# A change to a kernel

A Trainium2 kernel in raw Bass. Each change is traced through the code before it is run; then its result is given, and at the end why.

## The inputs

From the reference program:

~~~python
kernel_name = 'mk_adj_resnorm_d1_adj_r2_b901a1'
_drawn_inputs = setup_inputs
def setup_inputs(seed: int=0):
    np.random.seed(seed)
    _w = jnp.asarray
    def _rec_inputs():
        import jax
        import jax.numpy as jnp
        _gk = jax.random.key(seed)
        x = -1.394e-06 + 0.9999 * jax.random.normal(jax.random.fold_in(_gk, 1), (4096, 256), jnp.float32)
        _a = jax.random.bernoulli(jax.random.fold_in(_gk, 2), 0.000488281, (4096, 4096))
        _a = jnp.logical_or(_a, jnp.eye(4096, dtype=bool))
        adj = _a
        return (x, adj)
    x, adj = _rec_inputs()
    def _L0_gnn_setup():
        import jax, jax.numpy as jnp
        import numpy as np
        import math
        N = 4096
        D_IN = 256
        LOCAL_D = 256
        GLOBAL_D = 256
        key = jax.random.key(seed)
        ks = jax.random.split(key, 16)
        s = 1.0 / math.sqrt(D_IN)
        adj = jax.random.bernoulli(ks[0], 0.01, (N, N))
        adj = adj | jnp.eye(N, dtype=bool)
        return {'adj_matrix': adj, 'x': jax.random.normal(ks[1], (N, D_IN), jnp.float32), 'masked_x': jax.random.normal(ks[2], (N, D_IN), jnp.float32), 'Wlq': jax.random.normal(ks[3], (D_IN, LOCAL_D), jnp.float32) * s, 'Wlk': jax.random.normal(ks[4], (D_IN, LOCAL_D), jnp.float32) * s, 'Wlv': jax.random.normal(ks[5], (D_IN, D_IN), jnp.float32) * s, 'blv': jax.random.normal(ks[6], (D_IN,), jnp.float32) * 0.01, 'Wgq': jax.random.normal(ks[7], (D_IN, GLOBAL_D), jnp.float32) * s, 'Wgk': jax.random.normal(ks[8], (D_IN, GLOBAL_D), jnp.float32) * s, 'Wgv': jax.random.normal(ks[9], (D_IN, D_IN), jnp.float32) * s, 'bgv': jax.random.normal(ks[10], (D_IN,), jnp.float32) * 0.01, 'Wes': jax.random.normal(ks[11], (D_IN, 1), jnp.float32) * s, 'Wev': jax.random.normal(ks[12], (D_IN, D_IN), jnp.float32) * s, 'bev': jax.random.normal(ks[13], (D_IN,), jnp.float32) * 0.01}
    _L0_gnn_all = _L0_gnn_setup()
    _L0_gnn_in = {k: v for k, v in _L0_gnn_all.items() if k in ('masked_x', 'Wlq', 'Wlk', 'Wlv', 'blv', 'Wgq', 'Wgk', 'Wgv', 'bgv', 'Wes', 'Wev', 'bev')}
    del _L0_gnn_all
    return {'x': x, 'adj': adj, 'L0_gnn_masked_x': _L0_gnn_in['masked_x'], 'L0_gnn_Wlq': _L0_gnn_in['Wlq'], 'L0_gnn_Wlk': _L0_gnn_in['Wlk'], 'L0_gnn_Wlv': _L0_gnn_in['Wlv'], 'L0_gnn_blv': _L0_gnn_in['blv'], 'L0_gnn_Wgq': _L0_gnn_in['Wgq'], 'L0_gnn_Wgk': _L0_gnn_in['Wgk'], 'L0_gnn_Wgv': _L0_gnn_in['Wgv'], 'L0_gnn_bgv': _L0_gnn_in['bgv'], 'L0_gnn_Wes': _L0_gnn_in['Wes'], 'L0_gnn_Wev': _L0_gnn_in['Wev'], 'L0_gnn_bev': _L0_gnn_in['bev']}
def setup_inputs(seed=0):
    import zlib
    import numpy as np
    out = dict(_drawn_inputs(seed))
    spreads = {}
    factors = {'L0_gnn_blv': 8.0,
     'L0_gnn_Wgq': 8.0,
     'L0_gnn_Wgk': 8.0,
     'L0_gnn_Wgv': 24.336,
     'L0_gnn_bgv': 33.996,
     'L0_gnn_bev': 33.413}
    for name, (base, spread) in spreads.items():
        noise = np.random.default_rng([zlib.crc32(name.encode()), seed]).standard_normal(out[name].shape)
        drawn = base * np.exp(spread * noise) if base else spread * noise
        out[name] = jnp.asarray(drawn.astype(out[name].dtype))
    for name, factor in factors.items():
        out[name] = (out[name] * factor).astype(out[name].dtype)
    return out
~~~

## The kernel

This version passes the check below. Parts that the changes do not touch are left out, as marked.

~~~python
import numpy as np
import concourse.bass as bass
from concourse import mybir
from contextlib import ExitStack
F32 = mybir.dt.float32
F16 = mybir.dt.float16
I32 = mybir.dt.int32
U32 = mybir.dt.uint32
U16 = mybir.dt.uint16
U8 = mybir.dt.uint8
ALU = mybir.AluOpType
ACT = mybir.ActivationFunctionType
AX = mybir.AxisListType
N = 4096
D = 256
P = 128
H = D // P
TILES = N // P
GROUP = 512
GROUPS = N // GROUP
CHUNKS = GROUP // P
MASKED = -1000000000.0
UNLISTED = -1.0e30
SURE = 9.0e8
SCALE = 1.0 / 16.0
EPS = 1e-05
G = 8
NG = TILES // G
PAIRS = TILES // 2
WORDS = 256
SLOTS = 16
LEVELS = 2
LISTED = GROUP - P
LC = LISTED // P
CENTRE = 2048.0
EXPONENT = 0x7F800000
STEPS_OF_GROUP = 53
AHEAD = 4
ROWS = 8
def build(nc, x, adj, masked_x, Wlq, Wlk, Wlv, blv, Wgq, Wgk, Wgv, bgv, Wes, Wev, bev, out):
    ctx = ExitStack()
    with ctx:
        def sb(name, shape, dt=F32):
            return ctx.enter_context(nc.sbuf_tensor(name, shape, dt))
        def sem(name):
            return ctx.enter_context(nc.semaphore(name))
        half = lambda a: a.rearrange("(h p) n -> p h n", p=P)
        rows = lambda a: a.rearrange("(t p) d -> p t d", p=P)
        halves = lambda a: a.rearrange("p (h k) -> p h k", h=H)
        one = lambda a: a.rearrange("p a d -> p (a d)")
        x_all = sb("x_all", [P, TILES, D])
# ... lines 52 to 58 left out
        xT = [sb(f"xT{i}", [P, H, GROUP]) for i in range(2)]
        wT = {k: halves(v) for k, v in (("wlq", xT[0][:, 0, :]), ("wlk", xT[0][:, 1, :]), ("wgq", xT[1][:, 0, :]))}
        A = sb("A", [P, H, D])
        wevx = sb("wevx", [P, H, D + 2])
# ... lines 63 to 67 left out
        ident = sb("ident", [P, P])
        verdict = sb("verdict", [P, 4])
        general_i = sb("general_i", [P, 1], I32)
        before = sb("before", [P, P])
        ones = sb("ones", [P, P])
        mean_sq = sb("mean_sq", [P, P])
        eps_col = sb("eps_col", [P, 1])
        power = sb("power", [P, 1])
        word_row = sb("word_row", [P, WORDS])
# ... lines 77 to 79 left out
        zero_blk = sb("zero_blk", [P, P // 4], U32)
        xbarB = sb("xbarB", [P, H, P])
        gKT = sb("gKT", [P, H])
        adj_p = [sb(f"adj_p{i}", [P, 2, N], U8) for i in range(2)]
        or1 = sb("or1", [P, 2, 512], U32)
# ... lines 85 to 104 left out
        R = sb("R", [P, G, SLOTS + 2], F16)
# ... lines 106 to 111 left out
        carve = area[:, :, :].rearrange("p h n -> p (h n)")
        m_row = [carve[:, i * D:(i + 1) * D] for i in range(ROWS)]
        x_own = [carve[:, (ROWS + i) * D:(ROWS + i + 1) * D] for i in range(ROWS)]
        x_list = [carve[:, (2 * ROWS + LC * i) * D:(2 * ROWS + LC * (i + 1)) * D].rearrange("p (c d) -> p c d", c=LC)
                  for i in range(AHEAD)]
        mT = sb("mT", [P, H, P])
        TT = [sb(f"TT{i}", [P, H * P]) for i in range(2)]
        idx_t = [sb(f"idx_t{i}", [P, LC], U32) for i in range(AHEAD)]
        E = [sb(f"E{i}", [P, D + 2]) for i in range(AHEAD)]
        em = [sb(f"em{i}", [P, 1]) for i in range(2)]
        bias = [sb(f"bias{i}", [P, GROUP]) for i in range(2)]
        S = [sb(f"S{i}", [P, GROUP]) for i in range(2)]
        PT = [sb(f"PT{i}", [P, CHUNKS, P]) for i in range(2)]
        stT = [sb(f"stT{i}", [3, P]) for i in range(2)]
        OT = [sb(f"OT{i}", [P, H, P]) for i in range(2)]
        mx = [sb(f"mx{i}", [P, 1]) for i in range(2)]
        negm = [sb(f"negm{i}", [P, 1]) for i in range(AHEAD)]
        st = [sb(f"st{i}", [P, 8]) for i in range(AHEAD)]
        acc = [sb(f"acc{i}", [P, D]) for i in range(2)]
# ... lines 131 to 137 left out
        bank = [ctx.enter_context(nc.psum_tensor(f"bank{i}", [P, 512], F32)) for i in range(8)]
        S_ = {}
        def s(name):
            if name not in S_:
                S_[name] = sem("s_" + name)
            return S_[name]
# ... lines 144 to 147 left out
        nW = 10 * 16
        def loaded(name, t, buf, of, dmas=1):
            return 16 * dmas // of * (t - buf) + 16 * dmas
        for n in ["adj", "out"]:
            for i in range(2):
                s(f"{n}{i}")
        for i in range(AHEAD):
            s(f"gath{i}")
        for i in range(ROWS):
            s(f"rows{i}")
        LEAD = 4
        LAG = 2
        def tile(t):
            return not isinstance(t, int) or 0 <= t < TILES
        def listed(g):
            return not isinstance(g, int) or g < NG
        def some_wait(n):
            return not isinstance(n, int) or n > 0
        def schedule(eng, step):
            for j in range(G):
                step(0, j - LEAD, j, (j + G - LEAD) % G)
            with eng.Fori(1, NG - 1) as g:
                for j in range(G):
                    step(g, G * g + (j - LEAD), j, (j + G - LEAD) % G)
            for j in range(G + LEAD + LAG):
                step(NG - 1, G * (NG - 1) - LEAD + j, j, (j + G - LEAD) % G)
        block_ctx = nc.Block()
        block = block_ctx.__enter__()
        @block.sync
        def _(sp):
            def load_pair(p, buf):
                sp.dma_start(adj_p[buf][:, :, :], adj[bass.ts(p, 2 * P), :].rearrange("(j p) n -> p j n", p=P)).then_inc(s(f"adj{buf}"), 16)
            load_pair(0, 0)
            for name, a in (("wlq", Wlq), ("wlk", Wlk), ("wgq", Wgq)):
                sp.dma_start(w[name][:, :, :], half(a)).then_inc(s("w1"), 16)
            load_pair(1, 1)
            for q in range(4):
                ts = slice(q * TILES // 4, (q + 1) * TILES // 4)
                sp.dma_start(x_all[:, ts, :], rows(x)[:, ts, :]).then_inc(s("x"), 16)
            for name, a in (("wlv", Wlv), ("wgk", Wgk), ("wgv", Wgv)):
                sp.dma_start(w[name][:, :, :], half(a)).then_inc(s("w"), 16)
            sp.dma_start(wevx[:, :, 0:D], half(Wev)).then_inc(s("w"), 16)
            sp.dma_start(wevx[:, :, D + 1:D + 2], half(Wes), allow_slow_non_contiguous=True).then_inc(s("w"), 16)
            for i, a in ((1, bev), (2, blv)):
                sp.dma_start(three[i:i + 1, :], a.rearrange("(a n) -> a n", a=1)).then_inc(s("w"), 16)
            for b, a in ((blv_b, blv), (bev_b, bev), (bgv_b, bgv)):
                sp.dma_start(b[:, 0:D], a.rearrange("(a n) -> a n", a=1).broadcast_to([P, D])).then_inc(s("w"), 16)
            for p in range(2, G // 2):
                sp.wait_ge(s("or1"), p - 1)
                load_pair(p, p % 2)
            def rows_in(t, r):
                sp.dma_start(m_row[r], masked_x[bass.ts(t, P), :]).then_inc(s(f"rows{r}"), 16)
                sp.dma_start(x_own[r], x[bass.ts(t, P), :]).then_inc(s(f"rows{r}"), 16)
            rows_in(0, 0)
            def step(g, t, j, k):
                if tile(t + 5):
                    if some_wait(t - 2):
                        sp.wait_ge(s("norm"), t - 2)
                    rows_in(t + 5, (k + 5) % ROWS)
                first = (g + 1) * (G // 2)
                if listed(g + 1) and j == 0:
                    sp.wait_ge(s("or1"), first)
                    load_pair(first, 0)
                    load_pair(first + 1, 1)
                elif listed(g + 1) and j < G // 2 - 1:
                    sp.wait_ge(s("or1"), first + j)
                    load_pair(first + j + 1, (j + 1) % 2)
                if tile(t - 2):
                    sp.wait_ge(s("norm"), t - 1)
                    sp.dma_start(out[bass.ts(t - 2, P), :], o_t[k % 2][:, :]).then_inc(s(f"out{k % 2}"), 16)
            schedule(sp, step)
            for b in range(2):
                sp.wait_ge(s(f"out{b}"), 8 * TILES)
        @block.gpsimd
        def _(pool):
            g_ = nc.gpsimd
            g_.memset(ident[:, :], 0.0).then_inc(s("gconst"), 1)
            g_.memset(ones[:, :], 1.0).then_inc(s("gconst"), 1)
            g_.memset(zero_blk[:, :], 0).then_inc(s("gconst"), 1)
            g_.iota(word_row[:, :], [[1, WORDS]], base=0, channel_multiplier=0, allow_small_or_imprecise_dtypes=True).then_inc(s("gconst"), 1)
            pool.wait_ge(s("gconst"), 4)
            def own_block(p, j, buf):
                t = 2 * p + j
                blk = adj_p[buf][:, j, bass.ts(t, P)]
                g_.tensor_copy(one(mask_own[:, bass.ts(t, 1), :]), blk).then_inc(s("own"), 1)
                pool.wait_ge(s("own"), t + 1)
                pool.sem_inc(s("passed_p"), 1)
                g_.tensor_copy(adj_p[buf][:, j, :].bitcast(U32)[:, bass.ts(t, P // 4)], zero_blk[:, :]).then_inc(s("zeroed"), 1)
            def own_blocks(p, buf):
                pool.wait_ge(s(f"adj{buf}"), loaded("adj", p, buf, 2))
                pool.sem_inc(s("passed_p"), 1)
                for j in range(2):
                    own_block(p, j, buf)
            own_blocks(0, 0)
            g_.affine_select(out=ident[:, :], in_=ident[:, :], compare_op=ALU.not_equal, fill=1.0,
                             base=0, pattern=[[-1, P]], channel_multiplier=1).then_inc(s("const"), 1)
            g_.affine_select(out=before[:, :], in_=ones[:, :], compare_op=ALU.is_gt, fill=0.0,
                             base=0, pattern=[[1, P]], channel_multiplier=-1).then_inc(s("const"), 1)
            g_.memset(mean_sq[:, :], 1.0 / N).then_inc(s("const"), 1)
            g_.memset(eps_col[:, :], EPS).then_inc(s("const"), 1)
            g_.memset(power[:, :], -0.5).then_inc(s("const"), 1)
            g_.iota(place_row[:, :], [[1, LISTED]], base=0, channel_multiplier=0, allow_small_or_imprecise_dtypes=True).then_inc(s("const"), 1)
            g_.iota(place_col[:, :, :], [[0, G], [P, LC], [0, 2]], base=0, channel_multiplier=1, allow_small_or_imprecise_dtypes=True).then_inc(s("const"), 1)
            g_.iota(slot_row[:, :], [[1, SLOTS // 2]], base=0, channel_multiplier=0, allow_small_or_imprecise_dtypes=True).then_inc(s("const"), 1)
            for p in range(1, G // 2):
                own_blocks(p, p % 2)
            pool.wait_ge(s("x"), 64)
            n, k = TILES // 2, 0
            while n:
                g_.tensor_tensor(x_all[:, 0:n, :], x_all[:, 0:n, :], x_all[:, n:2 * n, :], ALU.add).then_inc(s("xsum"), 1)
                k += 1
                pool.wait_ge(s("xsum"), k)
                n //= 2
            pool.wait_ge(s("w"), nW)
            def step(g, t, j, k):
                if tile(t + 3):
                    r = (k + 3) % AHEAD
                    if j:
                        pool.wait_ge(s("idx"), g + 1)
                    if some_wait(t):
                        pool.wait_ge(s("OTp"), t)
                    pool.sem_inc(s("passed_p"), 1)
                    g_.tensor_copy(idx_t[r][:, :], one(idx_all[:, bass.ts(t + 3, 1), :])).then_inc(s("idxc"), 1)
                    pool.wait_ge(s("idxc"), t + 4)
                    pool.sem_inc(s("passed_p"), 1)
                    for c in range(LC):
                        g_.indirect_dma_start(out=x_list[r][:, c, :], out_offset=None, in_=x,
                                              in_offset=bass.IndirectOffsetOnAxis(ap=idx_t[r][:, c:c + 1], axis=0),
                                              bounds_check=N - 1).then_inc(s(f"gath{r}"), 16)
                if tile(t - 1):
                    b = (k + 1) % 2
                    pool.wait_ge(s("st"), 2 * t)
                    g_.tensor_tensor(ve[b][:, :], mv[b][:, 1:2], eps_col[:, :], ALU.add).then_inc(s("pw"), 1)
                    pool.wait_ge(s("pw"), 2 * t - 1)
                    g_.tensor_tensor(rstd[b][:, :], ve[b][:, :], power[:, :], ALU.pow).then_inc(s("pw"), 1)
                if listed(g + 1) and j < G // 2:
                    own_blocks((g + 1) * (G // 2) + j, j % 2)
            schedule(pool, step)
        @block.scalar
        def _(act):
            a_ = nc.scalar
            for i, k in enumerate(("wlq", "wlk", "wgq")):
                act.wait_ge(s("wT"), i + 1)
                a_.copy(wT[k][:, :, :], halves(bank[5 + i][:, :])).then_inc(s("wTc"), 1)
            act.wait_ge(s("prod"), 1)
            a_.mul(A[:, :, :], halves(bank[3][:, :]), SCALE).then_inc(s("prodc"), 1)
            act.wait_ge(s("prod"), 2)
            a_.copy(xbarB[:, :, :], halves(bank[2][:, 0:H * P])).then_inc(s("prodc"), 1)
            act.wait_ge(s("prod"), 3)
            a_.copy(gKT[:, :], bank[1][:, 0:H]).then_inc(s("prodc"), 1)
            act.wait_ge(s("prod"), 4)
            a_.copy(three[0:1, :], bank[0][0:1, 0:D]).then_inc(s("prodc"), 1)
            a_.copy(gV_b[:, :], bank[0][:, 0:D]).then_inc(s("prodc"), 1)
            act.wait_ge(s("prod"), 5)
            act.wait_ge(s("w"), nW)
            a_.mul(wevx[:, :, D], bank[4][:, 0:H], SCALE).then_inc(s("prodc"), 1)
            def step(g, t, j, k):
                if tile(t + 2):
                    b = k % 2
                    if some_wait(t + 1):
                        act.wait_ge(s("Sm"), t + 1)
                    else:
                        act.wait_ge(s("masks"), G)
                    a_.activation(bias[b][:, 0:P], one(mask_own[:, bass.ts(t + 2, 1), :]), ACT.Copy, scale=-UNLISTED, bias=UNLISTED).then_inc(s("bias"), 1)
                    a_.activation(bias[b][:, P:GROUP], one(mask_list[:, bass.ts(t + 2, 1), :]), ACT.Copy, scale=-UNLISTED, bias=UNLISTED).then_inc(s("bias"), 1)
                    act.wait_ge(s("mTp"), t + 3)
                    a_.copy(mT[:, :, :], halves(bank[6][:, 0:H * P])).then_inc(s("mT"), 1)
                if tile(t):
                    act.wait_ge(s("stp"), t + 1)
                    a_.copy(stT[k % 2][:, :], bank[4][0:3, 2 * P:3 * P]).then_inc(s("stT"), 1)
                if tile(t + 1):
                    r = (k + 1) % AHEAD
                    b = (k + 1) % 2
                    act.wait_ge(s("negm"), t + 2)
                    a_.activation(S[b][:, :], S[b][:, :], ACT.Exp, bias=negm[r][:, 0:1], accum_out=st[r][:, 2:3]).then_inc(s("exp"), 1)
                    a_.activation(st[r][:, 0:2], E[r][:, D:D + 2], ACT.Exp, bias=negm[r][:, 0:1]).then_inc(s("exp"), 1)
                if tile(t + 2):
                    b = k % 2
                    for h in range(H):
                        act.wait_ge(s("xTp"), 2 * (t + 2) + h + 1)
                        a_.copy(xT[b][:, h, :], bank[h][:, :]).then_inc(s("xT"), 1)
                    act.wait_ge(s("TTp"), t + 3)
                    a_.copy(TT[b][:, :], bank[6][:, 0:H * P]).then_inc(s("TT"), 1)
                if tile(t):
                    b = k % 2
                    act.wait_ge(s("OTp"), t + 1)
                    a_.copy(OT[b][:, :, :], halves(bank[4][:, 0:H * P])).then_inc(s("OT"), 1)
                if tile(t + 2):
                    act.wait_ge(s("Ep"), t + 3)
                    if some_wait(t - 1):
                        act.wait_ge(s("acc"), t - 1)
                    a_.copy(E[(k + 2) % AHEAD][:, :], bank[6][:, 0:D + 2]).then_inc(s("E"), 1)
            schedule(act, step)
        @block.vector
        def _(dve):
            v_ = nc.vector
            def pack(g, i):
                if True:
                    p = g * (G // 2) + i
                    a = adj_p[i % 2][:, :, :].bitcast(U32)
                    dve.wait_ge(s("zeroed"), 2 * p + 2)
                    v_.scalar_tensor_tensor(or1[:, :, :], a[:, :, 512:1024], 4, a[:, :, 0:512],
                                            ALU.logical_shift_left, ALU.bitwise_or).then_inc(s("or1"), 1)
                    dve.wait_ge(s("or1"), p + 1)
                    v_.scalar_tensor_tensor(or2[:, :, :], or1[:, :, 256:512], 2, or1[:, :, 0:256],
                                            ALU.logical_shift_left, ALU.bitwise_or).then_inc(s("or2"), 1)
# ... lines 354 to 429 left out
            def select(g):
                base, k = g * STEPS_OF_GROUP, 48
                gk = bank[7][:, 0:G * LC * 20].rearrange("p (c e) -> p c e", e=20)
                dve.wait_ge(s("G"), g + 1)
                v_.tensor_tensor(rel[:, :, :], place_col[:, :, :], gk[:, :, SLOTS:SLOTS + 2], ALU.subtract).then_inc(s("decode"), 1)
                k += 1
                dve.wait_ge(s("decode"), base + k)
                v_.tensor_tensor(hit[:, :, :].rearrange("p c (h e) -> p (c h) e", h=2),
                                 rel[:, :, :].rearrange("p c h -> p (c h)").unsqueeze(2).broadcast_to([P, G * LC * 2, 8]),
                                 slot_row[:, :].unsqueeze(1).broadcast_to([P, G * LC * 2, 8]), ALU.is_equal).then_inc(s("decode"), 1)
                k += 1
                dve.wait_ge(s("decode"), base + k)
                v_.tensor_tensor(hitk[:, :, :], hit[:, :, :], gk[:, :, 0:SLOTS], ALU.mult).then_inc(s("decode"), 1)
                k += 1
                dve.wait_ge(s("decode"), base + k)
                v_.reduce_sum(keyf[:, :], hitk[:, :, :], axis=AX.X).then_inc(s("decode"), 1)
                k += 1
                dve.wait_ge(s("decode"), base + k)
                v_.tensor_scalar(keyg[:, :], keyf[:, :], CENTRE - 1.0, 0.0, ALU.add, ALU.max).then_inc(s("decode"), 1)
                k += 1
                dve.wait_ge(s("decode"), base + k)
                v_.tensor_scalar(idx_all[:, bass.ts(g, G), :].rearrange("p t c -> p (t c)"), keyg[:, :], float(N - 1), None, ALU.min).then_inc(s("idx"), 1)
                assert k == STEPS_OF_GROUP
# ... lines 453 to 455 left out
            compact(0)
            masks(0)
            select(0)
            def scores(t, b, r):
                dve.wait_ge(s("E"), t + 1)
                v_.tensor_tensor(em[b][:, :], E[r][:, D:D + 1], E[r][:, D + 1:D + 2], ALU.max).then_inc(s("em"), 1)
                dve.wait_ge(s("bias"), 2 * t + 2)
                dve.wait_ge(s("Sp"), t + 1)
                if some_wait(t - 1):
                    dve.wait_ge(s("PTp"), t - 1)
                dve.sem_inc(s("passed_v"), 1)
                v_.tensor_tensor_reduce(out=S[b][:, :], in0=bank[2][:, :], in1=bias[b][:, :], scale=1.0, scalar=-3.0e38,
                                        op0=ALU.add, op1=ALU.max, accum_out=mx[b][:, 0:1]).then_inc(s("Sm"), 1)
                dve.wait_ge(s("Sm"), t + 1)
                dve.wait_ge(s("em"), t + 1)
                v_.tensor_scalar(negm[r][:, :], mx[b][:, :], em[b][:, :], -1.0, ALU.max, ALU.mult).then_inc(s("negm"), 1)
            def p_transposed(t, b):
                dve.wait_ge(s("PTp"), t + 1)
                v_.tensor_copy(PT[b][:, :, :], bank[3][:, :].rearrange("p (c q) -> p c q", c=CHUNKS)).then_inc(s("PT"), 1)
            def epilogue(t, j):
                b, r, q = j % 2, j % AHEAD, j % ROWS
                dve.wait_ge(s("exp"), 2 * t + 2)
                v_.reduce_sum(st[r][:, 3:4], st[r][:, 0:3], axis=AX.X).then_inc(s("ep"), 1)
                v_.tensor_copy(one(negm_all[:, bass.ts(t, 1), :]), negm[r][:, :]).then_inc(s("ep"), 1)
                dve.wait_ge(s("ep"), 3 * t + 1)
                v_.reciprocal(st[r][:, 4:5], st[r][:, 3:4]).then_inc(s("ep"), 1)
                dve.wait_ge(s("Wp"), t + 1)
                v_.scalar_tensor_tensor(acc[b][:, :], E[r][:, 0:D], st[r][:, 1:2], bank[5][:, 0:D], ALU.mult, ALU.add).then_inc(s("acc"), 1)
                dve.wait_ge(s("acc"), t + 1)
                dve.wait_ge(s("ep"), 3 * t + 3)
                dve.wait_ge(s(f"rows{q}"), loaded("rows", t, q, ROWS, 2))
                v_.scalar_tensor_tensor(acc2[b][:, :], acc[b][:, :], st[r][:, 4:5], m_row[q], ALU.mult, ALU.max).then_inc(s("y"), 1)
                dve.wait_ge(s("y"), 2 * t + 1)
                v_.tensor_tensor(y[b][:, :], acc2[b][:, :], x_own[q], ALU.add).then_inc(s("y"), 1)
                dve.wait_ge(s("y"), 2 * t + 2)
                dve.sem_inc(s("passed_v"), 1)
                v_.bn_stats(stats[b][:, :], y[b][:, :]).then_inc(s("st"), 1)
                dve.wait_ge(s("st"), 2 * t + 1)
                dve.sem_inc(s("passed_v"), 1)
                v_.bn_aggr(mv[b][:, :], stats[b][:, :]).then_inc(s("st"), 1)
            def normalise(t, b):
                dve.wait_ge(s("pw"), 2 * t + 2)
                if some_wait(t - 1):
                    dve.wait_ge(s(f"out{b}"), 8 * (t - b))
                v_.tensor_scalar(o_t[b][:, :], y[b][:, :], mv[b][:, 0:1], rstd[b][:, :], ALU.subtract, ALU.mult).then_inc(s("norm"), 1)
            def step(g, t, j, k):
                if tile(t):
                    p_transposed(t, k % 2)
                if tile(t + 1):
                    scores(t + 1, (k + 1) % 2, (k + 1) % AHEAD)
                if tile(t - 2):
                    normalise(t - 2, k % 2)
                if tile(t - 1):
                    epilogue(t - 1, (k + 7) % ROWS)
                if j == 0 and some_wait(g):
                    select(g)
                if listed(g + 1):
                    if 1 <= j <= G // 2:
                        pack(g + 1, j - 1)
                    elif j == G - 3:
                        decode(g + 1)
                    elif j == G - 2:
                        compact(g + 1)
                    elif j == G - 1:
                        masks(g + 1)
# ... lines 521 to 531 left out
        def _(pe):
# ... lines 533 to 548 left out
            def starts(g):
                pe.wait_ge(s("counts"), g + 1)
                t_.matmul(bank[7][:, 0:G], before[:, :], n_row[:, :], start=True, stop=True)
                t_.matmul(bank[7][:, G:2 * G], ones[:, :], n_row[:, :], start=True, stop=True).then_inc(s("offs"), 1)
            def slots(g):
                pe.wait_ge(s("R"), g + 1)
                pe.wait_ge(s("masks"), g * G + G)
                for t in range(G):
                    for c in range(LC):
                        o = (t * LC + c) * 20
                        last = t_.matmul(bank[7][:, o:o + SLOTS + 2],
                                         one(mask_list[:, bass.ts(g * G + t, 1), c * P:(c + 1) * P]),
                                         R[:, t, :], start=True, stop=True)
                last.then_inc(s("G"), 1)
            starts(0)
            slots(0)
            pe.wait_ge(s("xsum"), 5)
            pe.wait_ge(s("w"), nW)
            for h in range(H):
                last = t_.matmul(bank[2][:, h * P:(h + 1) * P], x_all[:, 0, h * P:(h + 1) * P], mean_sq[:, :], start=True, stop=True)
            last.then_inc(s("prod"), 1)
            pe.wait_ge(s("prodc"), 2)
            for c in range(H):
                for h in range(H):
                    last = t_.matmul(bank[1][:, c:c + 1], w["wgk"][:, h, c * P:(c + 1) * P], xbarB[:, h, 0:1],
                                     start=(h == 0), stop=(h == H - 1))
            last.then_inc(s("prod"), 1)
            for h in range(H):
                t_.matmul(bank[0][:, 0:D], xbarB[:, h, :], w["wgv"][:, h, :], start=(h == 0), stop=False)
            t_.matmul(bank[0][:, 0:D], ones[0:1, :], bgv_b[0:1, :], start=False, stop=True).then_inc(s("prod"), 1)
            pe.wait_ge(s("prodc"), 3)
            for h in range(H):
                for c in range(H):
                    last = t_.matmul(bank[4][:, h:h + 1], wT["wgq"][:, c, h * P:(h + 1) * P], gKT[:, c:c + 1],
                                     start=(c == 0), stop=(c == H - 1))
            last.then_inc(s("prod"), 1)
            pe.wait_ge(s("prodc"), 6)
            def step(g, t, j, k):
                if tile(t):
                    b = k % 2
                    pe.wait_ge(s("exp"), 2 * t + 1)
                    if some_wait(t):
                        pe.wait_ge(s("PT"), t)
                    for c in range(CHUNKS):
                        ins = t_.transpose(bank[3][:, c * P:(c + 1) * P], S[b][:, c * P:(c + 1) * P], ident[:, :])
                    ins.then_inc(s("PTp"), 1)
                if tile(t + 1):
                    b = (k + 1) % 2
                    pe.wait_ge(s("TT"), t + 2)
                    pe.wait_ge(s("xT"), 2 * t + 4)
                    if some_wait(t + 1):
                        pe.wait_ge(s("Sm"), t + 1)
                    for h in range(H):
                        ins = t_.matmul(bank[2][:, :], TT[b][:, h * P:(h + 1) * P], xT[b][:, h, :], start=(h == 0), stop=(h == H - 1))
                    ins.then_inc(s("Sp"), 1)
                if tile(t - 1):
                    pe.wait_ge(s("OT"), t)
                    pe.wait_ge(s("stT"), t)
                    if some_wait(t - 1):
                        pe.wait_ge(s("acc"), t - 1)
                    t_.matmul(bank[5][:, 0:D], stT[(k + 1) % 2][:, :], three[:, :], start=True, stop=False)
# ... lines 610 to 612 left out
                if tile(t):
                    pe.wait_ge(s("exp"), 2 * t + 2)
                    t_.transpose(bank[4][0:3, 2 * P:3 * P], st[k % AHEAD][:, 0:3], ident[:, :]).then_inc(s("stp"), 1)
                if tile(t + 2):
                    q, r = (k + 2) % ROWS, (k + 2) % AHEAD
                    pe.wait_ge(s(f"rows{q}"), loaded("rows", t + 2, q, ROWS, 2))
                    if some_wait(t + 2):
                        pe.wait_ge(s("E"), t + 2)
                    for h in range(H):
                        ins = t_.transpose(bank[6][:, h * P:(h + 1) * P], m_row[q][:, h * P:(h + 1) * P], ident[:, :])
                    ins.then_inc(s("mTp"), 1)
                    pe.wait_ge(s(f"gath{r}"), loaded("gath", t + 2, r, AHEAD, LC))
                    for h in range(H):
                        if some_wait(t + 2):
                            pe.wait_ge(s("xT"), 2 * t + h + 3)
                        t_.transpose(bank[h][:, 0:P], x_own[q][:, h * P:(h + 1) * P], ident[:, :])
                        for c in range(LC):
                            ins = t_.transpose(bank[h][:, (c + 1) * P:(c + 2) * P], x_list[r][:, c, h * P:(h + 1) * P], ident[:, :])
                        ins.then_inc(s("xTp"), 1)
                    pe.wait_ge(s("mT"), t + 3)
                    for o in range(H):
                        for h in range(H):
                            ins = t_.matmul(bank[6][:, o * P:(o + 1) * P], A[:, h, o * P:(o + 1) * P], mT[:, h, :],
                                            start=(h == 0), stop=(h == H - 1))
                    ins.then_inc(s("TTp"), 1)
                if j == G - 1 and listed(g + 1):
                    starts(g + 1)
                elif j == 0 and some_wait(g):
                    slots(g)
                if tile(t):
# ... lines 643 to 645 left out
                    for h in range(H):
                        t_.matmul(bank[4][:, h * P:(h + 1) * P], x_own[q][:, h * P:(h + 1) * P], PT[b][:, 0, :], start=True, stop=False)
                        for c in range(LC):
                            ins = t_.matmul(bank[4][:, h * P:(h + 1) * P], x_list[r][:, c, h * P:(h + 1) * P], PT[b][:, c + 1, :],
                                            start=False, stop=(c == LC - 1))
                    ins.then_inc(s("OTp"), 1)
                if tile(t + 2):
                    pe.wait_ge(s("TT"), t + 3)
                    for h in range(H):
                        ins = t_.matmul(bank[6][:, 0:D + 2], mT[:, h, :], wevx[:, h, :], start=(h == 0), stop=(h == H - 1))
                    ins.then_inc(s("Ep"), 1)
            schedule(pe, step)
            pe.wait_ge(s("verdict"), 4)
            t_.matmul(bank[7][:, 0:1], ones[:, :], verdict[:, 3:4], start=True, stop=True).then_inc(s("verdictp"), 1)
        block_ctx.__exit__(None, None, None)
        xT_all = area[:, :, :]
# ... lines 662 to 839 left out
_INS = ["x", "adj", "L0_gnn_masked_x", "L0_gnn_Wlq", "L0_gnn_Wlk", "L0_gnn_Wlv", "L0_gnn_blv", "L0_gnn_Wgq",
        "L0_gnn_Wgk", "L0_gnn_Wgv", "L0_gnn_bgv", "L0_gnn_Wes", "L0_gnn_Wev", "L0_gnn_bev"]
def kernel(**inputs):
# ... lines 843 to 846 left out
    for name in _INS:
        a = np.ascontiguousarray(inputs[name])
        arrays[f"in_{name}"] = a
        args.append(nc.dram_tensor(f"in_{name}", a.shape, mybir.dt.from_np(a.dtype), kind="ExternalInput").ap())
    args.append(nc.dram_tensor("out_rows", (N, D), F32, kind="ExternalOutput").ap())
# ... lines 852 to 855 left out
~~~

## The check

Each version is built for the chip and then run in the instruction-level simulator with its race detector on. The run must end, and the outputs must be finite and agree with the reference within bounds. A version can fail by a data race, a semaphore race, a deadlock, NaN or inf, wrong values, a read of memory that it has not written, or a refusal by the build. The simulator fills memory that was never written with NaN and refuses most reads of bytes that still belong to an earlier tile. The race detector takes semaphore waits and drains, with what follows from them, as order. Queue order serves between TensorE's matmuls and transposes, except in the row-tile case below; on another engine it does not order a compute instruction's write after an earlier compute instruction's read, whatever the distance. It also counts as data races, when nothing orders them, two engines on one PSUM bank and 32-partition quadrant, reads included; two matmuls from different row tiles of one tiling mode into one bank and quadrant; and two Pool instructions in which different Q7 cores both read or both write the same 16 partitions, the cores being counted from each operand's start partition. A wait on an engine's compute instruction covers its earlier compute instructions. Most reads of SBUF or PSUM bytes last written under another tensor's name are refused, padding included.

## Change 1, to the kernel above

~~~diff
--- before.py
+++ after.py
@@ -36,6 +36,7 @@
 EXPONENT = 0x7F800000
 STEPS_OF_GROUP = 53
 AHEAD = 4
+EARLY = 6
 ROWS = 8
 def build(nc, x, adj, masked_x, Wlq, Wlk, Wlv, blv, Wgq, Wgk, Wgv, bgv, Wes, Wev, bev, out):
     ctx = ExitStack()
@@ -70,7 +71,7 @@
         general_i = sb("general_i", [P, 1], I32)
         before = sb("before", [P, P])
         ones = sb("ones", [P, P])
-        mean_sq = sb("mean_sq", [P, P])
+        mean_col = sb("mean_col", [P, 1])
         eps_col = sb("eps_col", [P, 1])
         power = sb("power", [P, 1])
         word_row = sb("word_row", [P, WORDS])
@@ -114,6 +115,11 @@
         x_own = [carve[:, (ROWS + i) * D:(ROWS + i + 1) * D] for i in range(ROWS)]
         x_list = [carve[:, (2 * ROWS + LC * i) * D:(2 * ROWS + LC * (i + 1)) * D].rearrange("p (c d) -> p c d", c=LC)
                   for i in range(AHEAD)]
+        adj_first = [carve[:, (2 * ROWS + 8 * i) * D:(2 * ROWS + 8 * (i + 1)) * D].bitcast(U8).rearrange("p (j n) -> p j n", j=2)
+                     for i in range(2)]
+        free = x_all[:, :, :].rearrange("p t d -> p (t d)")
+        TT_early = [free[:, i * D:(i + 1) * D] for i in range(EARLY - 1)]
+        E_early = [free[:, EARLY * D + i * (D + 2):EARLY * D + (i + 1) * (D + 2)] for i in range(EARLY - 3)]
         mT = sb("mT", [P, H, P])
         TT = [sb(f"TT{i}", [P, H * P]) for i in range(2)]
         idx_t = [sb(f"idx_t{i}", [P, LC], U32) for i in range(AHEAD)]
@@ -148,15 +154,23 @@
         nW = 10 * 16
         def loaded(name, t, buf, of, dmas=1):
             return 16 * dmas // of * (t - buf) + 16 * dmas
-        for n in ["adj", "out"]:
-            for i in range(2):
-                s(f"{n}{i}")
+        for i in range(2):
+            s(f"out{i}")
+        for i in range(4):
+            s(f"adj{i}")
+            s(f"x{i}")
         for i in range(AHEAD):
             s(f"gath{i}")
         for i in range(ROWS):
             s(f"rows{i}")
         LEAD = 4
         LAG = 2
+        def TT_of(t, k):
+            return TT_early[t] if isinstance(t, int) and t < EARLY - 1 else TT[k % 2]
+        def E_of(t, k):
+            return E_early[t] if isinstance(t, int) and t < EARLY - 3 else E[k % AHEAD]
+        def early(t):
+            return isinstance(t, int) and t < EARLY
         def tile(t):
             return not isinstance(t, int) or 0 <= t < TILES
         def listed(g):
@@ -176,14 +190,16 @@
         @block.sync
         def _(sp):
             def load_pair(p, buf):
-                sp.dma_start(adj_p[buf][:, :, :], adj[bass.ts(p, 2 * P), :].rearrange("(j p) n -> p j n", p=P)).then_inc(s(f"adj{buf}"), 16)
+                sp.dma_start((adj_p + adj_first)[buf][:, :, :], adj[bass.ts(p, 2 * P), :].rearrange("(j p) n -> p j n", p=P)).then_inc(s(f"adj{buf}"), 16)
             load_pair(0, 0)
             for name, a in (("wlq", Wlq), ("wlk", Wlk), ("wgq", Wgq)):
                 sp.dma_start(w[name][:, :, :], half(a)).then_inc(s("w1"), 16)
             load_pair(1, 1)
+            load_pair(2, 2)
+            load_pair(3, 3)
             for q in range(4):
                 ts = slice(q * TILES // 4, (q + 1) * TILES // 4)
-                sp.dma_start(x_all[:, ts, :], rows(x)[:, ts, :]).then_inc(s("x"), 16)
+                sp.dma_start(x_all[:, ts, :], rows(x)[:, ts, :]).then_inc(s(f"x{q}"), 16)
             for name, a in (("wlv", Wlv), ("wgk", Wgk), ("wgv", Wgv)):
                 sp.dma_start(w[name][:, :, :], half(a)).then_inc(s("w"), 16)
             sp.dma_start(wevx[:, :, 0:D], half(Wev)).then_inc(s("w"), 16)
@@ -192,15 +208,13 @@
                 sp.dma_start(three[i:i + 1, :], a.rearrange("(a n) -> a n", a=1)).then_inc(s("w"), 16)
             for b, a in ((blv_b, blv), (bev_b, bev), (bgv_b, bgv)):
                 sp.dma_start(b[:, 0:D], a.rearrange("(a n) -> a n", a=1).broadcast_to([P, D])).then_inc(s("w"), 16)
-            for p in range(2, G // 2):
-                sp.wait_ge(s("or1"), p - 1)
-                load_pair(p, p % 2)
             def rows_in(t, r):
                 sp.dma_start(m_row[r], masked_x[bass.ts(t, P), :]).then_inc(s(f"rows{r}"), 16)
                 sp.dma_start(x_own[r], x[bass.ts(t, P), :]).then_inc(s(f"rows{r}"), 16)
-            rows_in(0, 0)
+            for t in range(EARLY):
+                rows_in(t, t)
             def step(g, t, j, k):
-                if tile(t + 5):
+                if tile(t + 5) and not early(t + 5):
                     if some_wait(t - 2):
                         sp.wait_ge(s("norm"), t - 2)
                     rows_in(t + 5, (k + 5) % ROWS)
@@ -228,37 +242,30 @@
             pool.wait_ge(s("gconst"), 4)
             def own_block(p, j, buf):
                 t = 2 * p + j
-                blk = adj_p[buf][:, j, bass.ts(t, P)]
+                a = (adj_p + adj_first)[buf]
+                blk = a[:, j, bass.ts(t, P)]
                 g_.tensor_copy(one(mask_own[:, bass.ts(t, 1), :]), blk).then_inc(s("own"), 1)
                 pool.wait_ge(s("own"), t + 1)
                 pool.sem_inc(s("passed_p"), 1)
-                g_.tensor_copy(adj_p[buf][:, j, :].bitcast(U32)[:, bass.ts(t, P // 4)], zero_blk[:, :]).then_inc(s("zeroed"), 1)
-            def own_blocks(p, buf):
-                pool.wait_ge(s(f"adj{buf}"), loaded("adj", p, buf, 2))
+                g_.tensor_copy(a[:, j, :].bitcast(U32)[:, bass.ts(t, P // 4)], zero_blk[:, :]).then_inc(s("zeroed"), 1)
+            def own_blocks(p, buf, first=False):
+                pool.wait_ge(s(f"adj{buf}"), 16 if first else loaded("adj", p - 2, buf, 2))
                 pool.sem_inc(s("passed_p"), 1)
                 for j in range(2):
                     own_block(p, j, buf)
-            own_blocks(0, 0)
+            own_blocks(0, 0, first=True)
             g_.affine_select(out=ident[:, :], in_=ident[:, :], compare_op=ALU.not_equal, fill=1.0,
                              base=0, pattern=[[-1, P]], channel_multiplier=1).then_inc(s("const"), 1)
             g_.affine_select(out=before[:, :], in_=ones[:, :], compare_op=ALU.is_gt, fill=0.0,
                              base=0, pattern=[[1, P]], channel_multiplier=-1).then_inc(s("const"), 1)
-            g_.memset(mean_sq[:, :], 1.0 / N).then_inc(s("const"), 1)
+            g_.memset(mean_col[:, :], 1.0 / N).then_inc(s("const"), 1)
             g_.memset(eps_col[:, :], EPS).then_inc(s("const"), 1)
             g_.memset(power[:, :], -0.5).then_inc(s("const"), 1)
             g_.iota(place_row[:, :], [[1, LISTED]], base=0, channel_multiplier=0, allow_small_or_imprecise_dtypes=True).then_inc(s("const"), 1)
             g_.iota(place_col[:, :, :], [[0, G], [P, LC], [0, 2]], base=0, channel_multiplier=1, allow_small_or_imprecise_dtypes=True).then_inc(s("const"), 1)
             g_.iota(slot_row[:, :], [[1, SLOTS // 2]], base=0, channel_multiplier=0, allow_small_or_imprecise_dtypes=True).then_inc(s("const"), 1)
             for p in range(1, G // 2):
-                own_blocks(p, p % 2)
-            pool.wait_ge(s("x"), 64)
-            n, k = TILES // 2, 0
-            while n:
-                g_.tensor_tensor(x_all[:, 0:n, :], x_all[:, 0:n, :], x_all[:, n:2 * n, :], ALU.add).then_inc(s("xsum"), 1)
-                k += 1
-                pool.wait_ge(s("xsum"), k)
-                n //= 2
-            pool.wait_ge(s("w"), nW)
+                own_blocks(p, p, first=True)
             def step(g, t, j, k):
                 if tile(t + 3):
                     r = (k + 3) % AHEAD
@@ -292,15 +299,23 @@
             act.wait_ge(s("prod"), 1)
             a_.mul(A[:, :, :], halves(bank[3][:, :]), SCALE).then_inc(s("prodc"), 1)
             act.wait_ge(s("prod"), 2)
-            a_.copy(xbarB[:, :, :], halves(bank[2][:, 0:H * P])).then_inc(s("prodc"), 1)
+            for h in range(H):
+                a_.copy(xbarB[:, h, :], bank[1 + h][:, 0:1].broadcast_to([P, P])).then_inc(s("prodc"), 1)
             act.wait_ge(s("prod"), 3)
-            a_.copy(gKT[:, :], bank[1][:, 0:H]).then_inc(s("prodc"), 1)
+            a_.copy(gKT[:, :], bank[3][:, 0:H]).then_inc(s("prodc"), 1)
             act.wait_ge(s("prod"), 4)
             a_.copy(three[0:1, :], bank[0][0:1, 0:D]).then_inc(s("prodc"), 1)
             a_.copy(gV_b[:, :], bank[0][:, 0:D]).then_inc(s("prodc"), 1)
             act.wait_ge(s("prod"), 5)
             act.wait_ge(s("w"), nW)
             a_.mul(wevx[:, :, D], bank[4][:, 0:H], SCALE).then_inc(s("prodc"), 1)
+            for t in range(EARLY):
+                act.wait_ge(s("mTp"), t + 1)
+                a_.copy(mT[:, :, :], halves(bank[6][:, 0:H * P])).then_inc(s("mT"), 1)
+                act.wait_ge(s("TTp"), t + 1)
+                a_.copy(TT_of(t, t)[:, :], bank[6][:, 0:H * P]).then_inc(s("TT"), 1)
+                act.wait_ge(s("Ep"), t + 1)
+                a_.copy(E_of(t, t)[:, :], bank[6][:, 0:D + 2]).then_inc(s("E"), 1)
             def step(g, t, j, k):
                 if tile(t + 2):
                     b = k % 2
@@ -310,6 +325,7 @@
                         act.wait_ge(s("masks"), G)
                     a_.activation(bias[b][:, 0:P], one(mask_own[:, bass.ts(t + 2, 1), :]), ACT.Copy, scale=-UNLISTED, bias=UNLISTED).then_inc(s("bias"), 1)
                     a_.activation(bias[b][:, P:GROUP], one(mask_list[:, bass.ts(t + 2, 1), :]), ACT.Copy, scale=-UNLISTED, bias=UNLISTED).then_inc(s("bias"), 1)
+                if tile(t + 2) and not early(t + 2):
                     act.wait_ge(s("mTp"), t + 3)
                     a_.copy(mT[:, :, :], halves(bank[6][:, 0:H * P])).then_inc(s("mT"), 1)
                 if tile(t):
@@ -320,19 +336,21 @@
                     b = (k + 1) % 2
                     act.wait_ge(s("negm"), t + 2)
                     a_.activation(S[b][:, :], S[b][:, :], ACT.Exp, bias=negm[r][:, 0:1], accum_out=st[r][:, 2:3]).then_inc(s("exp"), 1)
-                    a_.activation(st[r][:, 0:2], E[r][:, D:D + 2], ACT.Exp, bias=negm[r][:, 0:1]).then_inc(s("exp"), 1)
+                    a_.activation(st[r][:, 0:2], E_of(t + 1, k + 1)[:, D:D + 2], ACT.Exp, bias=negm[r][:, 0:1]).then_inc(s("exp"), 1)
                 if tile(t + 2):
                     b = k % 2
                     for h in range(H):
                         act.wait_ge(s("xTp"), 2 * (t + 2) + h + 1)
                         a_.copy(xT[b][:, h, :], bank[h][:, :]).then_inc(s("xT"), 1)
+                if tile(t + 2) and not early(t + 2):
+                    b = k % 2
                     act.wait_ge(s("TTp"), t + 3)
                     a_.copy(TT[b][:, :], bank[6][:, 0:H * P]).then_inc(s("TT"), 1)
                 if tile(t):
                     b = k % 2
                     act.wait_ge(s("OTp"), t + 1)
                     a_.copy(OT[b][:, :, :], halves(bank[4][:, 0:H * P])).then_inc(s("OT"), 1)
-                if tile(t + 2):
+                if tile(t + 2) and not early(t + 2):
                     act.wait_ge(s("Ep"), t + 3)
                     if some_wait(t - 1):
                         act.wait_ge(s("acc"), t - 1)
@@ -344,7 +362,7 @@
             def pack(g, i):
                 if True:
                     p = g * (G // 2) + i
-                    a = adj_p[i % 2][:, :, :].bitcast(U32)
+                    a = (adj_first[i - 2] if isinstance(g, int) and g == 0 and i >= 2 else adj_p[i % 2])[:, :, :].bitcast(U32)
                     dve.wait_ge(s("zeroed"), 2 * p + 2)
                     v_.scalar_tensor_tensor(or1[:, :, :], a[:, :, 512:1024], 4, a[:, :, 0:512],
                                             ALU.logical_shift_left, ALU.bitwise_or).then_inc(s("or1"), 1)
@@ -456,9 +474,9 @@
             compact(0)
             masks(0)
             select(0)
-            def scores(t, b, r):
+            def scores(t, b, r, Et):
                 dve.wait_ge(s("E"), t + 1)
-                v_.tensor_tensor(em[b][:, :], E[r][:, D:D + 1], E[r][:, D + 1:D + 2], ALU.max).then_inc(s("em"), 1)
+                v_.tensor_tensor(em[b][:, :], Et[:, D:D + 1], Et[:, D + 1:D + 2], ALU.max).then_inc(s("em"), 1)
                 dve.wait_ge(s("bias"), 2 * t + 2)
                 dve.wait_ge(s("Sp"), t + 1)
                 if some_wait(t - 1):
@@ -472,7 +490,7 @@
             def p_transposed(t, b):
                 dve.wait_ge(s("PTp"), t + 1)
                 v_.tensor_copy(PT[b][:, :, :], bank[3][:, :].rearrange("p (c q) -> p c q", c=CHUNKS)).then_inc(s("PT"), 1)
-            def epilogue(t, j):
+            def epilogue(t, j, Et):
                 b, r, q = j % 2, j % AHEAD, j % ROWS
                 dve.wait_ge(s("exp"), 2 * t + 2)
                 v_.reduce_sum(st[r][:, 3:4], st[r][:, 0:3], axis=AX.X).then_inc(s("ep"), 1)
@@ -480,7 +498,7 @@
                 dve.wait_ge(s("ep"), 3 * t + 1)
                 v_.reciprocal(st[r][:, 4:5], st[r][:, 3:4]).then_inc(s("ep"), 1)
                 dve.wait_ge(s("Wp"), t + 1)
-                v_.scalar_tensor_tensor(acc[b][:, :], E[r][:, 0:D], st[r][:, 1:2], bank[5][:, 0:D], ALU.mult, ALU.add).then_inc(s("acc"), 1)
+                v_.scalar_tensor_tensor(acc[b][:, :], Et[:, 0:D], st[r][:, 1:2], bank[5][:, 0:D], ALU.mult, ALU.add).then_inc(s("acc"), 1)
                 dve.wait_ge(s("acc"), t + 1)
                 dve.wait_ge(s("ep"), 3 * t + 3)
                 dve.wait_ge(s(f"rows{q}"), loaded("rows", t, q, ROWS, 2))
@@ -502,11 +520,11 @@
                 if tile(t):
                     p_transposed(t, k % 2)
                 if tile(t + 1):
-                    scores(t + 1, (k + 1) % 2, (k + 1) % AHEAD)
+                    scores(t + 1, (k + 1) % 2, (k + 1) % AHEAD, E_of(t + 1, k + 1))
                 if tile(t - 2):
                     normalise(t - 2, k % 2)
                 if tile(t - 1):
-                    epilogue(t - 1, (k + 7) % ROWS)
+                    epilogue(t - 1, (k + 7) % ROWS, E_of(t - 1, k + 3))
                 if j == 0 and some_wait(g):
                     select(g)
                 if listed(g + 1):
@@ -560,29 +578,56 @@
                                          one(mask_list[:, bass.ts(g * G + t, 1), c * P:(c + 1) * P]),
                                          R[:, t, :], start=True, stop=True)
                 last.then_inc(s("G"), 1)
-            starts(0)
-            slots(0)
-            pe.wait_ge(s("xsum"), 5)
+            for q in range(4):
+                pe.wait_ge(s(f"x{q}"), 16)
+                for t in range(q * TILES // 4, (q + 1) * TILES // 4):
+                    for h in range(H):
+                        last = t_.matmul(bank[1 + h][:, 0:1], x_all[:, t, h * P:(h + 1) * P], mean_col[:, :], start=(t == 0), stop=(t == TILES - 1))
+            last.then_inc(s("prod"), 1)
             pe.wait_ge(s("w"), nW)
-            for h in range(H):
-                last = t_.matmul(bank[2][:, h * P:(h + 1) * P], x_all[:, 0, h * P:(h + 1) * P], mean_sq[:, :], start=True, stop=True)
-            last.then_inc(s("prod"), 1)
-            pe.wait_ge(s("prodc"), 2)
+            pe.wait_ge(s("prodc"), 3)
             for c in range(H):
                 for h in range(H):
-                    last = t_.matmul(bank[1][:, c:c + 1], w["wgk"][:, h, c * P:(c + 1) * P], xbarB[:, h, 0:1],
+                    last = t_.matmul(bank[3][:, c:c + 1], w["wgk"][:, h, c * P:(c + 1) * P], xbarB[:, h, 0:1],
                                      start=(h == 0), stop=(h == H - 1))
             last.then_inc(s("prod"), 1)
             for h in range(H):
                 t_.matmul(bank[0][:, 0:D], xbarB[:, h, :], w["wgv"][:, h, :], start=(h == 0), stop=False)
             t_.matmul(bank[0][:, 0:D], ones[0:1, :], bgv_b[0:1, :], start=False, stop=True).then_inc(s("prod"), 1)
-            pe.wait_ge(s("prodc"), 3)
+            pe.wait_ge(s("prodc"), 4)
             for h in range(H):
                 for c in range(H):
                     last = t_.matmul(bank[4][:, h:h + 1], wT["wgq"][:, c, h * P:(h + 1) * P], gKT[:, c:c + 1],
                                      start=(c == 0), stop=(c == H - 1))
             last.then_inc(s("prod"), 1)
-            pe.wait_ge(s("prodc"), 6)
+            pe.wait_ge(s("prodc"), 7)
+            def masked_transposed(t, q):
+                pe.wait_ge(s(f"rows{q}"), loaded("rows", t, q, ROWS, 2))
+                if some_wait(t):
+                    pe.wait_ge(s("E"), t)
+                for h in range(H):
+                    ins = t_.transpose(bank[6][:, h * P:(h + 1) * P], m_row[q][:, h * P:(h + 1) * P], ident[:, :])
+                ins.then_inc(s("mTp"), 1)
+            def masked_keys(t):
+                pe.wait_ge(s("mT"), t + 1)
+                for o in range(H):
+                    for h in range(H):
+                        ins = t_.matmul(bank[6][:, o * P:(o + 1) * P], A[:, h, o * P:(o + 1) * P], mT[:, h, :],
+                                        start=(h == 0), stop=(h == H - 1))
+                ins.then_inc(s("TTp"), 1)
+            def masked_values(t):
+                pe.wait_ge(s("TT"), t + 1)
+                for h in range(H):
+                    ins = t_.matmul(bank[6][:, 0:D + 2], mT[:, h, :], wevx[:, h, :], start=(h == 0), stop=(h == H - 1))
+                ins.then_inc(s("Ep"), 1)
+            for t in range(EARLY):
+                if t == EARLY // 3:
+                    starts(0)
+                if t == 2 * EARLY // 3:
+                    slots(0)
+                masked_transposed(t, t)
+                masked_keys(t)
+                masked_values(t)
             def step(g, t, j, k):
                 if tile(t):
                     b = k % 2
@@ -599,7 +644,7 @@
                     if some_wait(t + 1):
                         pe.wait_ge(s("Sm"), t + 1)
                     for h in range(H):
-                        ins = t_.matmul(bank[2][:, :], TT[b][:, h * P:(h + 1) * P], xT[b][:, h, :], start=(h == 0), stop=(h == H - 1))
+                        ins = t_.matmul(bank[2][:, :], TT_of(t + 1, k + 1)[:, h * P:(h + 1) * P], xT[b][:, h, :], start=(h == 0), stop=(h == H - 1))
                     ins.then_inc(s("Sp"), 1)
                 if tile(t - 1):
                     pe.wait_ge(s("OT"), t)
@@ -615,12 +660,8 @@
                     t_.transpose(bank[4][0:3, 2 * P:3 * P], st[k % AHEAD][:, 0:3], ident[:, :]).then_inc(s("stp"), 1)
                 if tile(t + 2):
                     q, r = (k + 2) % ROWS, (k + 2) % AHEAD
-                    pe.wait_ge(s(f"rows{q}"), loaded("rows", t + 2, q, ROWS, 2))
-                    if some_wait(t + 2):
-                        pe.wait_ge(s("E"), t + 2)
-                    for h in range(H):
-                        ins = t_.transpose(bank[6][:, h * P:(h + 1) * P], m_row[q][:, h * P:(h + 1) * P], ident[:, :])
-                    ins.then_inc(s("mTp"), 1)
+                    if not early(t + 2):
+                        masked_transposed(t + 2, q)
                     pe.wait_ge(s(f"gath{r}"), loaded("gath", t + 2, r, AHEAD, LC))
                     for h in range(H):
                         if some_wait(t + 2):
@@ -629,12 +670,8 @@
                         for c in range(LC):
                             ins = t_.transpose(bank[h][:, (c + 1) * P:(c + 2) * P], x_list[r][:, c, h * P:(h + 1) * P], ident[:, :])
                         ins.then_inc(s("xTp"), 1)
-                    pe.wait_ge(s("mT"), t + 3)
-                    for o in range(H):
-                        for h in range(H):
-                            ins = t_.matmul(bank[6][:, o * P:(o + 1) * P], A[:, h, o * P:(o + 1) * P], mT[:, h, :],
-                                            start=(h == 0), stop=(h == H - 1))
-                    ins.then_inc(s("TTp"), 1)
+                    if not early(t + 2):
+                        masked_keys(t + 2)
                 if j == G - 1 and listed(g + 1):
                     starts(g + 1)
                 elif j == 0 and some_wait(g):
@@ -649,11 +686,8 @@
                             ins = t_.matmul(bank[4][:, h * P:(h + 1) * P], x_list[r][:, c, h * P:(h + 1) * P], PT[b][:, c + 1, :],
                                             start=False, stop=(c == LC - 1))
                     ins.then_inc(s("OTp"), 1)
-                if tile(t + 2):
-                    pe.wait_ge(s("TT"), t + 3)
-                    for h in range(H):
-                        ins = t_.matmul(bank[6][:, 0:D + 2], mT[:, h, :], wevx[:, h, :], start=(h == 0), stop=(h == H - 1))
-                    ins.then_inc(s("Ep"), 1)
+                if tile(t + 2) and not early(t + 2):
+                    masked_values(t + 2)
             schedule(pe, step)
             pe.wait_ge(s("verdict"), 4)
             t_.matmul(bank[7][:, 0:1], ones[:, :], verdict[:, 3:4], start=True, stop=True).then_inc(s("verdictp"), 1)
~~~

### Trace

1. The diff in order.
- `EARLY = 6`; `mean_sq` [P,P] becomes `mean_col` [P,1].
- `adj_first` is carved from `area`; `TT_early` and `E_early` are carved from `x_all`.
- Semaphores `adj0..3` and `x0..3`; selectors `TT_of`, `E_of`, `early`.
- SP: pairs 2 and 3 load at once, the `or1` waits go, `rows_in` for 0..5 is issued up front.
- Pool: first-group blocks use four buffers; the tree sum and the `x`, `xsum`, `w` waits go.
- ACT: `xbarB` comes from banks 1 and 2, `gKT` from bank 3; an early loop fills mT, TT, E.
- DVE: `pack` picks `adj_first`; `scores` and `epilogue` take `Et`.
- PE: mean by accumulation, `starts(0)`/`slots(0)` moved, masked work split into helpers, six tiles early.

2. Extents. `adj_first[0]` spans floats 4096..6144 and `adj_first[1]` 6144..8192; each is 2048 floats, 8192 bytes, hence [2, 4096] U8. The definition of `area` is left out; the printed `xT_all = area[:, :, :]` fits H*N = 8192 floats, exactly enough. `TT_early` covers 0..1280 of `x_all` and `E_early` 1536..2310, inside 8192.

3. Does a gather overwrite `adj_first` too soon? `x_list` spans floats 4096..7168. The first gather is Pool step j=1, t=-3, behind `pool.wait_ge(s("idx"), g + 1)`. That increment is the end of `select(0)` on DVE, after DVE's group-0 packs, which themselves waited for `zeroed` up to 8, and Pool waited for the loads before zeroing. Reads, zero writes and loads all precede the gather. All views share one tensor name, so no foreign-name read arises.

4. Adjacency counts. Pairs 0..3 each wait for 16 on their own semaphore. Pair 4 waits for 8*(2-0)+16 = 32 on `adj0`, its second load; pair 5 for 8*(3-1)+16 = 32 on `adj1`; pair 6 for 48; pair 31 (buffer 1) for 8*(29-1)+16 = 240, the fifteenth load of `adj1`: pairs 1, 5, 7, ..., 31 are 1+14 = 15 loads. The reloads of buffers 0 and 1 follow `or1` >= 4. In `pack`, i=2,3 with integer g=0 use `adj_first`; later groups use `adj_p`. These agree.

5. Mean. For each of 32 tiles, lhsT is [128 rows, 128 features] and the rhs is [128,1] of 1/N; bank 1 and bank 2 each hold one group, start at t=0 and stop at t=31. The two interleaved groups are in different banks, so, as the Trainium skill states for the zero region, one `first_mm` does not clear the other's bits. Each quarter waits for its own DMA. The ACT copy broadcasts a PSUM column to [P,P] in fp32 SBUF, which ScalarE may do. The value equals the old column-wise mean.

6. Who orders `mean_col`? It is Pool's third `const` increment. The old matmul had `xsum` >= 5, and `starts(0)` before it, both later than that memset. The new matmul has `x0..3` and whatever stands in the omitted PE lines, where the transposes need `ident`, the first `const` increment. Whether that wait asks for 1, or for 3 or more, is not printed. This stays open as a residual risk of a data race.

7. Product semaphores. `prodc`: A 1, xbar halves 2 and 3, gKT 4, three 5, gV_b 6, wevx 7. PE waits for 3 before reusing bank 3 (A read by then) and reading both xbar halves, 4 before `gKT`, 7 before the early loop. `prod` remains 1..5. Banks 0..4 have all been read by ACT when 7 arrives, and banks 5..7 earlier on the same engine.

8. Early loop on bank 6. Tile 0: PE transposes (`mTp` 1), ACT copies `mT`; PE writes keys after `mT` 1; ACT copies TT; PE writes values after `TT` 1; ACT copies E. Tile 1 starts behind `E` >= 1. A single `mT` is rewritten only after the next `mTp`, issued after the matmuls reading the old one, and a wait covers those. For tile 5 the counts end at 6.

9. Deadlock? PE stops at t=2 in `starts(0)` on `counts`, and at t=4 in `slots(0)` on `R` and `masks` 8, while ACT waits for `mTp`. Formerly both calls preceded the mean, when ACT could not get past `prod` 2, so group-0 decode, compact and masks needed nothing from later ACT work. `select(0)` waits for `G`, given by `slots(0)`. ACT's step waits for `masks` only after its early loop. No cycle.

10. `x_all` overwrite. ACT writes `TT_early[0]` after `TTp` 1, later on PE than every mean matmul, which had waited for all four x loads. Both WAR and WAW close.

11. Slot handover. Early tiles 0..4 use `TT_early`, tile 5 uses `TT[1]`. Group 0 is unrolled, t=-4..3, so tile t+2 runs to 5, all early. At g=1, j=0, t=4, k=4: `TT_of(5,5)` with symbolic t gives `TT[1]`, matching. E: tiles 0..2 early, 3,4,5 in `E[3]`, `E[0]`, `E[1]`. Group 0's last score is tile 4 with k=3: `E[0]`. Epilogue of tile 2 at t=3 uses `E_early[2]`; at t=4, tile 3, k+3=7 gives `E[3]`. Correct.

12. First reuse: tile 6 takes `E[2]`, fresh; tile 7 takes `E[3]` behind `acc` >= 4, tile 3's accumulate; tile 8 takes `E[0]` behind 5. `TT[1]` for tile 7 follows `TTp` 8, issued after tile 5's score matmul. `masked_transposed(6)` waits for `E` 6. All closed.

13. Did dropping `mT`, `TT`, `E` waits in group-0 steps remove order elsewhere? Bank h is guarded by `xT`; bank 2 by `Sm`; banks 4 and 5 by `OT`, `stT`, `acc`. At the tail, t=30 and 31, the masked waits are absent as well, with bank 4 used alike, so that reuse does not lean on them. Three lines before the `OTp` matmuls are left out.

14. Rows: six slots load up front, tiles 6 and 7 go to fresh slots, tile 8 to slot 0 behind `norm` >= 1. Each wait is 32 for the first use. PE's early rows wait also covers the later `x_own` reads.

15. No certain fault appears. The riskiest access closed by a line is the gather over `adj_first`, held by the `idx` wait. The open point is `mean_col` without `xsum`, resting on an unseen `const` wait; if that is too low, a data race comes first. A pass is forecast.

Verdict before the run: it passes the check (chance of passing: 75 in 100).

### Result

The version passed the check.

## Why change 1 passed

A near version read memory that it had not written, or went out of bounds:

~~~text
RuntimeError: Attempt to read data for sbuf tensor TT1 (id: 75) accessed memory that's uninitialized
~~~

From that version to this one:

~~~diff
--- before.py
+++ after.py
@@ -119,6 +119,6 @@
                      for i in range(2)]
         free = x_all[:, :, :].rearrange("p t d -> p (t d)")
-        TT_early = [free[:, i * D:(i + 1) * D] for i in range(EARLY)]
-        E_early = [free[:, EARLY * D + i * (D + 2):EARLY * D + (i + 1) * (D + 2)] for i in range(EARLY)]
+        TT_early = [free[:, i * D:(i + 1) * D] for i in range(EARLY - 1)]
+        E_early = [free[:, EARLY * D + i * (D + 2):EARLY * D + (i + 1) * (D + 2)] for i in range(EARLY - 3)]
         mT = sb("mT", [P, H, P])
         TT = [sb(f"TT{i}", [P, H * P]) for i in range(2)]
@@ -167,7 +167,7 @@
         LAG = 2
         def TT_of(t, k):
-            return TT_early[t] if isinstance(t, int) and t < EARLY else TT[k % 2]
+            return TT_early[t] if isinstance(t, int) and t < EARLY - 1 else TT[k % 2]
         def E_of(t, k):
-            return E_early[t] if isinstance(t, int) and t < EARLY else E[k % AHEAD]
+            return E_early[t] if isinstance(t, int) and t < EARLY - 3 else E[k % AHEAD]
         def early(t):
             return isinstance(t, int) and t < EARLY
@@ -314,7 +314,7 @@
                 a_.copy(mT[:, :, :], halves(bank[6][:, 0:H * P])).then_inc(s("mT"), 1)
                 act.wait_ge(s("TTp"), t + 1)
-                a_.copy(TT_early[t], bank[6][:, 0:H * P]).then_inc(s("TT"), 1)
+                a_.copy(TT_of(t, t)[:, :], bank[6][:, 0:H * P]).then_inc(s("TT"), 1)
                 act.wait_ge(s("Ep"), t + 1)
-                a_.copy(E_early[t], bank[6][:, 0:D + 2]).then_inc(s("E"), 1)
+                a_.copy(E_of(t, t)[:, :], bank[6][:, 0:D + 2]).then_inc(s("E"), 1)
             def step(g, t, j, k):
                 if tile(t + 2):
~~~

The easy place to break is the handover from Python-integer tiles to the loop variable of `eng.Fori`. Group 0 is unrolled with `t` from -4 to 3, so its `tile(t + 2)` reaches tile 5. All six early tiles are therefore filled by the early loop. Inside the `Fori`, `isinstance(t, int)` is false, so `TT_of` and `E_of` always name the rings. An early tile first read there must already lie in its ring slot.

The first symbolic step is `t` = 4, `k` = 4. PE scores tile 5 through `TT_of(t + 1, k + 1)`, which is `TT[1]`. DVE reads tile 5's E in `E[1]`, and the epilogue reads tile 3's in `E[3]` (`k + 3` = 7). Tile 4 follows from `E[0]`.

The bounds `t < EARLY - 1` and `t < EARLY - 3` keep only tiles 0 to 4 and 0 to 2 in `x_all`. The early loop, writing through `TT_of(t, t)` and `E_of(t, t)`, puts tile 5 in `TT[1]` and tiles 3, 4, 5 in `E[3]`, `E[0]`, `E[1]`.

The near version had `t < EARLY` in both and wrote `TT_early[t]`. `TT[1]` was then unwritten at tile 5's score. The message names `TT1`; the instruction is likely that matmul. The rule, that most reads of unwritten bytes are refused, comes from the check and the message.

On a chip. No chip run of this version is shown, and a pass in the simulator leaves that open.

The trace in hindsight. The forecast was right. Step 11 decided it, matching `TT_of(5,5)` with `TT[1]` and tile 3 with `E[3]`; step 12 checked the first reuse.

Step 4 is false in "pair 31 (buffer 1) for 8*(29-1)+16 = 240, the fifteenth load". There are 16 pairs. The last is 15, waiting for 8*(13-1)+16 = 112, the seventh load of `adj1`: pairs 1, 5, 7, 9, 11, 13, 15. The counts still agree.

Step 6 rested on left-out PE lines; the clean run settles that the detector found the `mean_col` read ordered, though the line is not printed. Step 9 leaned on unprinted group-0 code, and the run ended. Step 2 took the size of `area` partly from its later use.

To carry over. When early iterations are moved to separate buffers chosen by `isinstance(t, int)`, find for each reader the first iteration whose index is a loop variable, and check that every tile read from there on was written to the ring slot that the symbolic form names.
